# A change to a kernel

A Trainium2 kernel in raw Bass. Each change is traced through the code before it is run; then its result is given, and at the end why.

## The inputs

From the reference program:

~~~python
kernel_name = 'mk_gnn_resnorm_d2_gnn_r8_3e3e88'
~~~

The reference program's inputs, by name, type and shape:

~~~text
x: float32 [6250, 256]
src: int32 [200000]
dst: int32 [200000]
edge_attr_64: float32 [200000, 64]
edge_weight: float32 [200000]
L0_gnn_W_edge: float32 [64, 64]
L0_gnn_W_n2m: float32 [128, 256]
L0_gnn_Wq: float32 [128, 128]
L0_gnn_bq: float32 [128]
L0_gnn_Wk: float32 [128, 128]
L0_gnn_bk: float32 [128]
L0_gnn_Wv: float32 [128, 128]
L0_gnn_bv: float32 [128]
L0_gnn_We: float32 [128, 64]
L0_gnn_Wskip: float32 [128, 128]
L0_gnn_bskip: float32 [128]
L0_gnn_Wbeta: float32 [1, 384]
L0_gnn_W_m2n: float32 [256, 128]
L1_gnn_wq: float32 [256, 256]
L1_gnn_bq: float32 [256]
L1_gnn_wk: float32 [256, 256]
L1_gnn_bk: float32 [256]
L1_gnn_wv: float32 [256, 256]
L1_gnn_bv: float32 [256]
L1_gnn_ws: float32 [256, 256]
L1_gnn_bs: float32 [256]
L1_gnn_we: float32 [1, 1]
L1_gnn_be: float32 [1]
L1_gnn_g1: float32 [256]
L1_gnn_b1: float32 [256]
L1_gnn_g2: float32 [256]
L1_gnn_b2: float32 [256]
L1_gnn_w_ff1: float32 [256, 512]
L1_gnn_b_ff1: float32 [512]
L1_gnn_w_ff2: float32 [512, 256]
L1_gnn_b_ff2: float32 [256]
~~~

## The kernel

This version passes the check below. Parts that the changes do not touch are left out, as marked.

~~~python
from contextlib import ExitStack
import numpy as np
import concourse.bass as bass
from concourse import mybir
F32, BF16, I32 = mybir.dt.float32, mybir.dt.bfloat16, mybir.dt.int32
ALU = mybir.AluOpType
ACT = mybir.ActivationFunctionType
ENGINE = mybir.EngineType
AX = mybir.AxisListType
P = 128
N, E, D = 6250, 200000, 256
DM, DR, HEADS = 128, 64, 4
OUTC = DM // HEADS
NW = -(-N // P)
NP = NW * P
JT = 4
SUPER = JT * P
NS = -(-E // SUPER)
# ... lines 19 to 21 left out
NC = -(-(NS + NW - 1) // CH)
NPAIR = NC * CH
SG = -(-NS // P)
# ... lines 25 to 27 left out
OHS = 4
LEAD = 5
SUMMED = (((), (), (0,), (1, 2), (3,), (4, 5), (6,), (7,)),
          ((), (), (0,), (1,), (2, 3), (4,), (5, 6), (7,)))
ONE_HOTS = ((), (), (2, 3), (4,), (5, 6), (7,), (), ())
SLOTS = 2 * CH
# ... lines 34 to 39 stand in the diff
        eng.wait_ge(sem, value)
def stand_by(eng, gate, sem, value):
    if isinstance(value, int):
        after(eng, sem, value)
    else:
        eng.wait_ge(sem, value)
        eng.sem_inc(gate, 1)
def build(nc, a, out):
    ctx = ExitStack()
    with ctx:
        def sb(name, shape, dt=F32):
            return ctx.enter_context(nc.sbuf_tensor(name, shape, dt))
        def sem(name):
            return ctx.enter_context(nc.semaphore(name))
# ... lines 54 to 56 left out
        q0_d = dram("q0_d", (NW, P, DM))
        xr_d = dram("xr_d", (NW, P, DM))
# ... lines 59 to 63 left out
        ident = sb("ident", [P, P])
        iota_row = sb("iota_row", [P, P])
        iota_col = sb("iota_col", [P, 1])
        ones = sb("ones", [P, P])
        tri = sb("tri", [P, P])
# ... lines 69 to 73 left out
        w_n2m = sb("w_n2m", [P, 2, DM])
        w_qkvs = sb("w_qkvs", [P, 4 * DM])
        b_qkvs = sb("b_qkvs", [P, 4 * DM])
        w_edge = sb("w_edge", [DR, DR])
        w_et = sb("w_et", [DR, DM])
        w_c = sb("w_c", [P, DM])
        w_beta = sb("w_beta", [P, 3, DM])
        w_gate = sb("w_gate", [P, 2, DM])
# ... lines 82 to 93 left out
        sched = sb("sched", [P, SG, 3], I32)
        sched_w = sb("sched_w", [P, SG, 3], I32)
        sched_f = sb("sched_f", [P, SG, 3])
        n_win = sb("n_win", [P, SG])
        d_win = sb("d_win", [P, SG])
        start = sb("start", [P, SG])
        base_tab = sb("base_tab", [P, NPAIR])
        node_tab = sb("node_tab", [P, NPAIR])
        keep_tab = sb("keep_tab", [P, NPAIR])
        pair_tab = sb("pair_tab", [1, NPAIR, 4], I32)
        land_tab = sb("land_tab", [1, NPAIR, 2], I32)
        slot_tab = sb("slot_tab", [1, NPAIR], I32)
        start_tab = sb("start_tab", [1, SG * P], I32)
        src_all = sb("src_all", [P, NS * JT], I32)
        last_pair = sb("last_pair", [P, 4])
        last_int = sb("last_int", [1, P], I32)
        ps = ctx.enter_context(nc.psum_tensor("ps", [P, 8, 512], F32))
# ... lines 111 to 113 left out
        pair_no, t_of, w_of = [dst_row[b][:, 0:NPAIR].bitcast(F32) for b in range(3)]
        row_i, slot_i, even_i = (dst_row[3][0:1, 0:NPAIR], ea[0][0:1, 0:NPAIR].bitcast(I32),
                                 ea[1][0:1, 0:NPAIR].bitcast(I32))
        fresh, rest = ea[2][:, 0:NPAIR], ea[3][:, 0:NPAIR]
# ... lines 118 to 126 left out
        begun = oh_space[:, 0:SG * NPAIR].rearrange("p (g n) -> p g n", g=SG)
# ... lines 128 to 141 left out
        full = sb("full", [P, P])
# ... lines 143 to 159 left out
        msg_space = sb("msg", [P, OHS * JT * (DM + HEADS)])
        msg = [msg_space[:, b * JT * (DM + HEADS):(b + 1) * JT * (DM + HEADS)].rearrange("p (j n) -> p j n", j=JT)
               for b in range(OHS)]
        stepped = msg_space[:, 0:SG * NPAIR].rearrange("p (g n) -> p g n", g=SG)
# ... lines 164 to 166 left out
        def slot_buffers(*shape):
            bufs = []
            for b in range(U):
# ... lines 170 to 172 left out
                bufs.append(buf.rearrange("p (k n) -> p k n", n=shape[1]) if len(shape) == 2 else buf)
            return bufs
        def norm_buffers():
            return [slot_buffers(n) for n in (6, 2, 1, 1)]
        nrow, nacc, nsum, nres = slot_buffers(D), slot_buffers(D + 1), slot_buffers(D + 1), slot_buffers(D + 1)
        nT, nT2, nden = slot_buffers(4, P), slot_buffers(4, P), slot_buffers(HEADS)
        shared = list(used)
# ... lines 180 to 190 stand in the diff
        s_cst = sem("constants_and_windows_ready")
        s_start = sem("starts_ready")
        s_begun = sem("begun_and_last_ready")
        s_pairs = sem("pairs_and_last_ready")
        s_tab = sem("tables_ready")
        s_wcp, s_wc = sem("edge_weight_product"), sem("edge_weight_ready")
        s_phase = sem("phase_done")
        phases = [0]
        def end_phase(eng, n):
            eng.drain().then_inc(s_phase, 1)
            eng.wait_ge(s_phase, 5 * n)
        def held(ap, slot):
            return ap[:, bass.ds(slot, 1), :, :].rearrange("p o j n -> p (o j) n")
        def load_row(engine, ap, low=None, top=None, because=None):
# ... lines 205 to 209 left out
        def window(ap, w):
            return ap[bass.ds(w, 1)].rearrange("o p c -> (o p) c")
        def node_rows(ap, w):
            return ap[bass.ds(w * P, P), :]
        def slots(name):
            return [sem(f"{name}{b}") for b in range(U)]
        n0 = dict(load=slots("n0_loaded"), store=slots("n0_stored"), m=sem("n0_m"), mT=sem("n0_mT"),
                  big=sem("n0_projected"), kv=sem("n0_biased"))
        loaded = slots("n_loaded")
        n1 = dict(load=loaded, store=slots("n1_stored"), z=sem("n1_gate_sum"), en=sem("n1_gate_exp"),
                  mix=sem("n1_mixed"), tp=sem("n1_mixedT"), tc=sem("n1_mixedT_copied"), y=sem("n1_out"),
                  x1=sem("n1_x1"), xt=sem("n1_x1T"), xc=sem("n1_x1T_copied"),
                  q=sem("n1_qT"), qc=sem("n1_qT_copied"), qk=sem("n1_qk"), high=sem("n1_high"), low=sem("n1_low"), split=sem("n1_split"))
        def turns(b):
            return -(-(NW - b) // U)
        def loaded2(b, k):
            return 48 * (turns(b) + k)
        n2 = dict(load=loaded, store=slots("n2_stored"), mean=sem("n2_attention"), tp=sem("n2_T"),
# ... lines 228 to 231 left out
        roots2 = [(sem(f"n2_var{r}"), sem(f"n2_rstd{r}")) + tuple(bufs) for r, bufs in enumerate((norm_att, norm_ffn, norm_end))]
        def edge_sems(n):
# ... lines 234 to 236 left out
            s = {x: sem(f"l{n}_{x}") for x in names if n == 0 or x not in ("e", "added")}
            for x in ("gathered", "stored"):
                s[x] = [sem(f"l{n}_{x}{b}") for b in range(2)]
            return s
        s_l = [edge_sems(0), edge_sems(1)]
        for x in ("ld_row", "ld_q", "ld_ea"):
            s_l[0][x] = s_l[1][x] = [sem(f"{x}{b}") for b in range(PLACES)]
        s_kept = sem("sources_loaded_indices_kept")
        s_idx = [sem(f"ld_idx{st}") for st in range(CH)]
# ... lines 246 to 248 left out
        L0, L1 = Layer(), Layer()
        L0.s, L0.H, L0.D, L0.table, L0.q_d, L0.acc_d, L0.AW = s_l[0], HEADS, DM, kv_d, q0_d, acc0_d, DM + HEADS
        L1.s, L1.H, L1.D, L1.table, L1.q_d, L1.acc_d, L1.AW = s_l[1], 1, D, x1_d, q1_d, acc1_d, D + 1
        L0.oht, L0.qw = [b[:, 0:SUPER] for b in place], [b[:, SUPER:SUPER + DM] for b in place]
        L1.oht = [b[:, 0:HB].bitcast(BF16) for b in place]
        L1.qw = [b[:, HB:HB + 3 * (D + 1) // 2 + 1].bitcast(BF16)[:, 0:3 * (D + 1)] for b in place]
        L0.rows, L1.rows = kv_rows, x1_rows
        L0.summed, L1.summed = SUMMED
        L0.idx_before, L1.idx_before = 0, 16 * NC
        L0.loads_before, L1.loads_before = 0, 16 * NPAIR // PLACES
        L0.idx_sem, L1.idx_sem = s_idx, [s_idx[0]] * CH
        for L in (L0, L1):
            L.R = NI * L.H
        def chunks(eng, emit):
            emit(0, 0, True, False)
            for c in range(1, NC):
                emit(c, c % 2, True, True)
            emit(NC, NC % 2, False, True)
        def loads_done(L, c, st):
# ... lines 268 to 286 stand in the diff
                return ps[:, 2 * b, :]
            return ps[:, 2 * b:2 * b + 2, :].rearrange("p k n -> p (k n)")
        def e_ps(b):
            return ps[:, 2 * b + 1, :]
        def agg_ps(L, b):
            return ps[:, 4 + b, 0:L.AW]
        turn_ps = ps[:, 6, :]
        arr_ps, back_ps, so_ps = ps[:, 7, 0:P], ps[:, 7, P:P + 2 * NI], ps[:, 6, 3 * P:3 * P + HEADS]
# ... lines 295 to 329 stand in the diff
                def free_idx(c):
                    wait(s["masked"], c - 1)
                def load_idx(c, par, steps):
                    for st in steps:
                        wait(s_idx[st], 16 * c)
                        t = sp.value_load(pair_tab[0:1, CH * c + st, 0:1])
                        sp.dma_start(idx[par][:, st, :], a["idx"][bass.ds(t, 1)].rearrange("o p c -> (o p) c"))\
                          .then_inc(s_idx[st], 16)
                def keep_idx(c, par):
                    for st in range(CH):
                        wait(s_idx[st], 16 * (c + 1))
                    sp.dma_start(window(idx_d, c), idx[par][:, :, :].rearrange("p s j -> p (s j)")).then_inc(s_kept, 16)
                def load_idx_chunk(c, par):
                    wait(s_idx[0], L.idx_before + 16 * c)
                    sp.dma_start(idx[par][:, :, :].rearrange("p s j -> p (s j)"), window(idx_d, c)).then_inc(s_idx[0], 16)
# ... lines 345 to 370 left out
                def emit(c, par, scores, sums):
# ... lines 372 to 381 left out
                    for st in range(CH):
# ... lines 383 to 385 left out
                        if st == (1 if L is L0 else 2) and not last:
                            free_idx(c + 1)
                            if L is L0:
                                wait(s_kept, 16 * (c + 1))
# ... lines 390 to 396 left out
                for b in range(2):
                    sp.wait_ge(s["stored"][b], 16 * NPAIR // 2)
                sp.wait_ge(s_kept, 16 * (NC + 1))
            edge_loads(L0)
            end_phase(sp, 2)
            def n1_load(w, b, k):
                wait(n1["x1"], w - U + 1)
                sp.dma_start(nacc[b][:, 0:L0.AW], window(acc0_d, sp.value_load(last_int[0:1, bass.ds(w, 1)]))).then_inc(n1["load"][b], 16)
                sp.dma_start(nxr[b][:, :], window(xr_d, w)).then_inc(n1["load"][b], 16)
                sp.dma_start(nrow[b][:, :], node_rows(a["x"], w)).then_inc(n1["load"][b], 16)
            def n1_store_x1(w, b, k):
                wait(n1["x1"], w + 1)
                sp.dma_start(node_rows(x1_d, w), nres[b][:, 0:D]).then_inc(n1["store"][b], 16)
            def n1_store_q(w, b, k):
                wait(n1["split"], w + 1)
                sp.dma_start(window(q1_d, w).rearrange("p (k n) -> p k n", k=3), nq[b][:, :, :])\
# ... lines 413 to 419 stand in the diff
            def n2_load(w, b, k):
                wait(n2["tp"], w - U + 1)
                wait(n2["skip"], w - U + 1)
                wait(n2["load"][b], loaded2(b, k))
                sp.dma_start(nacc[b][:, :], window(acc1_d, sp.value_load(last_int[0:1, bass.ds(w, 1)]))).then_inc(n2["load"][b], 16)
                sp.dma_start(nrow[b][:, :], node_rows(x1_d, w)).then_inc(n2["load"][b], 16)
            def n2_load_again(w, b, k):
                wait(roots2[2][0], w - U + 1)
                wait(n2["load"][b], loaded2(b, k) + 32)
                sp.dma_start(nagain[b][:, :], node_rows(x1_d, w)).then_inc(n2["load"][b], 16)
            def n2_store(w, b, k):
                wait(n2["res"], w + 1)
                sp.dma_start(node_rows(out, w), nres[b][:, 0:D]).then_inc(n2["store"][b], 16)
            pipeline(sp, (n2_load, -2), (n2_load_again, 1), (n2_store, 6))
            for b in range(U):
                sp.wait_ge(n2["store"][b], 16 * turns(b))
        @block.gpsimd
        def _(pool):
# ... lines 438 to 440 left out
            pool.drain().then_inc(s_iota, 1)
# ... lines 442 to 470 left out
            for h in (HEADS, 1):
                pool.affine_select(out=sel_j[h][:, :], in_=sel_j[h][:, :], compare_op=ALU.is_ge, fill=0.0, base=h - 1,
                                   pattern=[[h, NI]], channel_multiplier=-1)
# ... lines 474 to 480 stand in the diff
                s = L.s
                summed = s["msg" if L is L0 else "agg"]
                starts = {}
                for t in range(NS):
# ... lines 485 to 491 stand in the diff
                    after(pool, s["gathered"][t % 2], 64 * (t // 2))
                    for j in range(JT):
                        pool.indirect_dma_start(
                            out=L.rows[:, t % SLOTS, j, 0:D], out_offset=None, in_=L.table,
                            in_offset=bass.IndirectOffsetOnAxis(ap=src_all[:, t * JT + j:t * JT + j + 1], axis=0))\
# ... lines 497 to 505 left out
            def n1_split(w, b, k):
# ... lines 507 to 509 left out
                pool.tensor_tensor(nq[b][:, 2, :], nlow[b][:, :], nq[b][:, 1, :], ALU.subtract).then_inc(n1["split"], 1)
# ... lines 511 to 516 left out
            def n2_skip(w, b, k):
                pool.wait_ge(n2["load"][b], loaded2(b, k) + 32)
                after(pool, roots2[0][0], w - U + 1)
                pool.tensor_tensor(nskip[b][:, :], nrow[b][:, :], rows1[:, BS, :], ALU.add).then_inc(n2["skip"], 1)
            def n2_x2_bias(w, b, k):
                pool.wait_ge(n2["x2"], w + 1)
                after(pool, roots2[1][0], w - U + 1)
                pool.tensor_tensor(nup[b][:, :], nx2[b][:, :], rows1[:, BF2, :], ALU.add).then_inc(n2["up"], 1)
            def n2_x1_bias(w, b, k):
                pool.wait_ge(n2["load"][b], loaded2(b, k + 1))
                pool.tensor_tensor(nagain[b][:, :], nagain[b][:, :], rows1[:, B2, :], ALU.add).then_inc(n2["end"], 1)
            pipeline(pool, (n2_skip, -1), (n2_x1_bias, 4), (n2_x2_bias, 2), (root(roots2[1]), 4), (root(roots2[0]), 1),
# ... lines 529 to 549 stand in the diff
                def spread_nodes(c, st):
                    c, st = c + st // CH, st % CH
                    g = CH * c + st
# ... lines 553 to 571 left out
                def messages(c, par, st):
                    wait(s["agg"], CH * c + st - OHS + 1)
                    act.activation(msg[st % OHS][:, :, :].rearrange("p j (h c) -> p j h c", h=HEADS)[:, :, :, OUTC],
                                   prob[par][:, st * JT:(st + 1) * JT, :], ACT.Copy).then_inc(s["msgp"], 1)
                def store(c, st):
# ... lines 577 to 579 left out
                    act.dma_start(window(L.acc_d, g), acc[st % ACCS][:, 0:L.AW]).then_inc(s["stored"][b], 16)
# ... lines 581 to 664 left out
            def n1_high(w, b, k):
                wait(n1["qk"], w + 1)
                act.activation(nq[b][:, 0, :], ps[:, 2 * b, 0:D + 1], ACT.Copy, scale=D ** -0.5).then_inc(n1["high"], 1)
# ... lines 668 to 685 left out
            pipeline(act, (n2_T, 0), (n2_gelu, 3), (n2_x2T, 2))
        @block.vector
        def _(v):
            v.wait_ge(s_iota, 1)
            v.tensor_scalar(ident[:, :], iota_row[:, :], iota_col[:, 0:1], None, ALU.is_equal)
# ... lines 691 to 777 stand in the diff
                slot = {}
                def first_node(c, par):
                    v.wait_ge(s["ld_row"][0], loads_done(L, c, 0))
                    v.tensor_tensor(rel_first[par][0:H, :], dst_row[0][0:H, 0:1], base_tab[0:H, bass.ds(CH * c, 1)],
                                    ALU.subtract).then_inc(s["first"], 1)
                def add_edges(c, par, st):
                    b = st % 2
                    kv = held(kv_rows, slot[CH * c + st]).rearrange("p j (m n) -> p j m n", m=2)
                    v.wait_ge(s["landed"], CH * c + st + 1)
                    v.wait_ge(s["e"], CH * c + st + 1)
                    v.tensor_tensor(kv, kv, e_ps(b).rearrange("p (j n) -> p j n", j=JT).unsqueeze(2)
                                    .to_broadcast([P, JT, 2, DM]), ALU.add).then_inc(s["added"], 1)
# ... lines 790 to 809 left out
                def mask(c, par):
                    for st in range(CH if L is L0 else 1):
                        v.wait_ge(L.idx_sem[st], L.idx_before + 16 * (c + 1))
                    dst = idx[par][:, :, 0:JT]
# ... lines 814 to 843 left out
                def scan_tiles(c, par):
# ... lines 845 to 850 left out
                    ends = (fwd[0:R, P - 1:P], bwd[0:R, 0:1], pen_r[0:R, 0:1], carry_r[0:R, 0:1])
# ... lines 852 to 882 left out
                def subtract(c, par):
# ... lines 884 to 1001 left out
            def n1_mean(w, b, k):
                v.wait_ge(n1["load"][b], 48 * (k + 1))
# ... lines 1004 to 1017 left out
            def n1_mix(w, b, k):
# ... lines 1019 to 1023 left out
                v.scalar_tensor_tensor(mixed[b], more_x[b], nz[b][:, 5:6], mean[b], ALU.mult, ALU.add)\
                 .then_inc(n1["mix"], 1)
            def n1_residual(w, b, k):
                v.wait_ge(n1["y"], w + 1)
# ... lines 1028 to 1034 stand in the diff
                v.wait_ge(n1["high"], w + 1)
                after(v, n1["split"], w - U + 1)
                v.scalar_tensor_tensor(nlow[b][:, :], ps[:, 2 * b, 0:D + 1], D ** -0.5, nq[b][:, 0, :],
                                       ALU.mult, ALU.subtract).then_inc(n1["low"], 1)
                yield
            pipeline(v, [(n1_norm, 3), (n1_mix, 1), (n1_mean, 0), (n1_residual, 2), (n1_low, 4)])
# ... lines 1041 to 1043 left out
            def n2_weights(w, b, k):
                v.wait_ge(n2["load"][b], loaded2(b, k) + 32)
# ... lines 1046 to 1048 left out
            def n2_mean(w, b, k):
                v.tensor_scalar(nsum[b][:, :], nacc[b][:, :], nden[b][:, 1:2], None, ALU.mult).then_inc(n2["mean"], 1)
# ... lines 1051 to 1070 left out
            def n2_norm2(w, b, k):
# ... lines 1072 to 1076 left out
                v.scalar_tensor_tensor(nend[b][:, :], nffn[b][:, :], rstd[b][:, 0:1], nagain[b][:, :], ALU.mult, ALU.add)
                yield from moments(nend[b][:, :], b, roots2[2])
            def n2_norm3(w, b, k):
                after(v, n2["store"][b], 16 * k)
                normal(nres[b][:, 0:D], nend[b][:, :], w, b, roots2[2]).then_inc(n2["res"], 1)
                yield
# ... lines 1083 to 1121 stand in the diff
                slot = {}
                def edge_keys(c, st):
                    c, st = c + st // CH, st % CH
                    g, b = CH * c + st, st % 2
                    if L is L0:
                        after(pe, s["added"], g - 1)
# ... lines 1128 to 1146 left out
                def bias_products(par, st):
                    if L is L1:
                        for j in range(JT):
                            n = st * JT + j
                            i = mm(qb_ps[par][:, 3 * n:3 * (n + 1)], L.oht[st % PLACES][:, j * P:(j + 1) * P],
                                   L.qw[st % PLACES][:, D::D + 1])
# ... lines 1153 to 1176 stand in the diff
                    pe.wait_ge(s["msg"], g + 1)
                    pe.wait_ge(s["msgp"], g + 1)
                    after(pe, s["acc"], g - 1)
                    summed = msg[st % OHS] if L is L0 else held(x1_rows, slot.pop(g))
                    for j in range(JT):
                        i = mm(agg_ps(L, b), oh[:, st % OHS, j, :], summed[:, j, :], j == 0, j == JT - 1)
# ... lines 1183 to 1260 left out
            def n2_T(w, b, k):
                pe.wait_ge(n2["mean"], w + 1)
                for m in range(4):
                    part = nsum[b] if m < 2 else nrow[b]
# ... lines 1265 to 1276 left out
            def n2_up(w, b, k):
                pe.wait_ge(n2["xc"], w + 1)
                for f in range(4):
                    for m in range(2):
                        i = mm(ps[:, 2 * b + 1, f * P:(f + 1) * P], w_f1[:, m, f * P:(f + 1) * P], nT[b][:, m, :],
                               m == 0, m == 1)
                i.then_inc(n2["u"], 1)
            def n2_down(w, b, k):
                pe.wait_ge(n2["g"], w + 1)
                for m in range(4):
# ... lines 1287 to 1293 stand in the diff
    def arr(v):
        return np.asarray(v)
    def halves(m):
        m = arr(m)
        return m.reshape(-1, P, m.shape[1]).transpose(1, 0, 2)
    x, src, dst = arr(x), arr(src), arr(dst)
# ... lines 1300 to 1308 left out
    before = np.full(EP, -1, dst.dtype)
# ... lines 1310 to 1312 left out
    sched = np.zeros((SG * P, 3), dst.dtype)
# ... lines 1314 to 1319 left out
    sched = sched.reshape(SG, P, 3).transpose(1, 0, 2)
    k1t = np.concatenate([arr(w["L1_gnn_wk"]).T, arr(w["L1_gnn_bk"])[:, None]], axis=1)
    arrays = {
        "xT": xp.T.reshape(2, P, NP).transpose(1, 0, 2), "x": xp, "idx": idx, "src": tiles(padded(src, 0)).transpose(1, 0, 2).reshape(P, NS * JT), "dst_row": dstp.reshape(NS, SUPER),
# ... lines 1324 to 1344 left out
~~~

## The check

Each version is built for the chip and then run in the instruction-level simulator with its race detector on. The run must end, and the outputs must be finite and agree with the reference within bounds. A version can fail by a data race, a semaphore race, a deadlock, NaN or inf, wrong values, a read of memory that it has not written, or a refusal by the build. The simulator fills memory that was never written with NaN and refuses most reads of bytes that still belong to an earlier tile.

## Change 1, to the kernel above

~~~diff
--- before.py
+++ after.py
@@ -34,6 +34,7 @@
 NO_NODE = 1 << 20
 BY_DVE = 2
 U = 4
+AT_COUNTS, AT_STARTS, AT_PAIRS, AT_LAST = 6, 14, 26, 38
 EPS = 1e-5
 def after(eng, sem, value):
     if not (isinstance(value, int) and value <= 0):
@@ -180,11 +181,16 @@
         nx, nh, nbig, nxr, nlow, nz = (slot_buffers(2, P), slot_buffers(D), slot_buffers(4 * DM), slot_buffers(DM),
                                        slot_buffers(D + 1), slot_buffers(8))
         norm_x1 = norm_buffers()
+        LB = 3
+        late = [msg_space[:, b * 640:(b + 1) * 640] for b in range(LB)]
+        lx = [t[:, 0:2 * P].rearrange("p (k n) -> p k n", n=P) for t in late]
+        lT, lq, lxr = [[t[:, k * P:(k + 1) * P] for t in late] for k in (2, 3, 4)]
         nq = [msg_space[:, b * 512:b * 512 + 512].bitcast(BF16)[:, 0:3 * (D + 1)].rearrange("p (k n) -> p k n", k=3) for b in range(U)]
         used[:] = shared
         nskip, natt, nx2, nup, nffn, nagain, nend = [slot_buffers(D) for _ in range(7)]
         norm_att, norm_ffn, norm_end = norm_buffers(), norm_buffers(), norm_buffers()
         s_w = sem("weights_loaded")
+        s_w0 = sem("first_weights_loaded")
         s_sched = sem("sched_loaded")
         s_iota = sem("iotas_ready")
         s_zst = sem("zeros_stored")
@@ -268,19 +274,27 @@
             return L.loads_before + 16 * (CH // PLACES * c + st // PLACES + 1)
         def more(c, st):
             return not (isinstance(c, int) and CH * c + st >= NPAIR)
-        def pipeline(eng, *items):
+        def late_turns(b):
+            return -(-(NW - b) // LB)
+        def late_loads(b, k):
+            return 16 * (turns(b) + k + 1)
+        def stored1(b, k):
+            return 32 * ((late_turns(b) if b < LB else 0) + k)
+        def pipeline(eng, *items, between=(), bufs=U):
             def step(n):
+                for part in between[n] if n in between else ():
+                    part()
                 for item in items:
                     at = []
                     for stage, lag in item if isinstance(item, list) else [item]:
                         if 0 <= n - lag < NW:
-                            k, b = divmod(n - lag, U)
+                            k, b = divmod(n - lag, bufs)
                             at.append(stage(n - lag, b, k))
                     while isinstance(item, list) and at:
                         at = [stage for stage in at if next(stage, "ended") != "ended"]
                         eng.drain()
             lags = [lag for item in items for stage, lag in (item if isinstance(item, list) else [item])]
-            for n in range(min(0, *lags), NW + max(lags)):
+            for n in range(min([0] + lags), NW + max(lags)):
                 step(n)
         def q_ps(L, b):
             if L.H == HEADS:
@@ -295,35 +309,45 @@
         qb_ps = [ps[:, 7, 208 + 3 * NI * b:208 + 3 * NI * (b + 1)] for b in range(2)]
         @block.sync
         def _(sp):
-            gate = sem("sp_gate")
             def wait(s, value):
-                stand_by(sp, gate, s, value)
-            sp.dma_start(sched[:, :, :], a["sched"]).then_inc(s_sched, 16)
+                after(sp, s, value)
+            first_loads = [
+                (w_n2m[:, :, :], a["w_n2m"]), (w_qkvs[:, :], a["w_qkvs"]),
+                (b_qkvs[:, :], a["b_qkvs"].partition_broadcast(P)),
+            ]
+            for dst, src in first_loads:
+                sp.dma_start(dst, src).then_inc(s_w0, 16)
+            assert len(first_loads) == N_FIRST
             loads = [
-                (w_n2m[:, :, :], a["w_n2m"]), (w_qkvs[:, :], a["w_qkvs"]), (w_edge[:, :], a["w_edge"]),
+                (w_edge[:, :], a["w_edge"]),
                 (w_et[:, :], a["w_et"]), (w_m2n[:, :], a["w_m2n"]), (w_q1[:, :, :], a["w_q1"]), (b_q1[:, :], a["b_q1"]),
                 (w_k1t[:, :, :], a["w_k1t"]), (w_v1[:, :, :], a["w_v1"]), (w_s1[:, :, :], a["w_s1"]),
                 (w_f1[:, :, :], a["w_f1"]), (b_f1[:, :], a["b_f1"]), (w_f2[:, :, :], a["w_f2"]),
-                (b_qkvs[:, :], a["b_qkvs"].partition_broadcast(P)),
                 (w_beta[:, :, :].rearrange("p k n -> p (k n)"), a["w_beta"].partition_broadcast(P)),
                 (rows1[:, :, :].rearrange("p k n -> p (k n)"), a["rows1"].partition_broadcast(P)),
                 (we_be[:, :], a["we_be"].partition_broadcast(P)),
             ]
-            for dst, src in loads:
-                sp.dma_start(dst, src).then_inc(s_w, 16)
-            assert len(loads) == N_WEIGHTS
-            sp.dma_start(src_all[:, :], a["src"]).then_inc(s_kept, 16)
+            def other_loads():
+                sp.dma_start(sched[:, :, :], a["sched"]).then_inc(s_sched, 16)
+                sp.dma_start(src_all[:, :], a["src"]).then_inc(s_kept, 16)
+                for dst, src in loads:
+                    sp.dma_start(dst, src).then_inc(s_w, 16)
+                assert len(loads) == N_WEIGHTS
             def n0_load(w, b, k):
                 wait(n0["m"], w - U + 1)
                 sp.dma_start(nx[b][:, :, :], a["xT"][:, :, bass.ds(w * P, P)]).then_inc(n0["load"][b], 16)
-            def n0_store_q(w, b, k):
-                wait(n0["kv"], w + 1)
-                sp.dma_start(window(q0_d, w), nbig[b][:, 0:DM]).then_inc(n0["store"][b], 16)
-            pipeline(sp, (n0_load, -3), (n0_store_q, 1))
-            for b in range(U):
-                sp.wait_ge(n0["store"][b], 48 * turns(b))
+            pipeline(sp, (n0_load, -3), between={1: [other_loads]})
+            sp.wait_ge(s_tab, 1)
+            def late_load(w, b, k):
+                wait(n0["m"], NW + w - LB + 1 if w >= LB else U * (turns(b) - 1) + b + 1)
+                sp.dma_start(lx[b], a["xT"][:, :, bass.ds(w * P, P)]).then_inc(n0["load"][b], 16)
+            def late_store(w, b, k):
+                wait(n0["kv"], NW + w + 1)
+                sp.dma_start(window(q0_d, w), lq[b]).then_inc(n1["store"][b], 16)
+            pipeline(sp, (late_load, -2), (late_store, 1), bufs=LB)
+            for b in range(LB):
+                sp.wait_ge(n1["store"][b], 32 * late_turns(b))
             sp.wait_ge(s_zst, 32)
-            sp.wait_ge(s_tab, 1)
             end_phase(sp, 1)
             def edge_loads(L):
                 s = L.s
@@ -413,7 +437,7 @@
                   .then_inc(n1["store"][b], 16)
             pipeline(sp, (n1_load, -1), (n1_store_x1, 3), (n1_store_q, 4))
             for b in range(U):
-                sp.wait_ge(n1["store"][b], 32 * turns(b))
+                sp.wait_ge(n1["store"][b], stored1(b, turns(b)))
             end_phase(sp, 3)
             edge_loads(L1)
             end_phase(sp, 4)
@@ -474,7 +498,10 @@
             pool.drain().then_inc(s_iota, 1)
             pool.dma_start(acc0_d[NPAIR], zero_rows[:, 0:L0.AW]).then_inc(s_zst, 16)
             pool.dma_start(acc1_d[NPAIR], zero_rows[:, 0:L1.AW]).then_inc(s_zst, 16)
-            end_phase(pool, 1)
+            pool.drain().then_inc(s_phase, 1)
+            for b in range(U):
+                pool.wait_ge(n0["store"][b], 16 * turns(b))
+            pool.wait_ge(s_tab, 1)
             pool.wait_ge(s_kept, 16)
             gate = sem("pool_gate")
             def gathers(L):
@@ -485,7 +512,7 @@
                     if t % 8 == LEAD - 1:
                         k = t - LEAD + 1
                         starts.update(zip(range(k, k + 8), load_row(ENGINE.Pool, start_tab[0:1, k:k + 8], 0, NPAIR)))
-                    if t >= LEAD:
+                    if t >= (SLOTS if L is L0 else LEAD):
                         stand_by(pool, gate, s["score"], starts[t - LEAD + 1])
                     if t >= SLOTS:
                         stand_by(pool, gate, summed, starts.pop(t - SLOTS + 1))
@@ -529,21 +556,28 @@
                      (root(roots2[2]), 5))
         @block.scalar
         def _(act):
-            gate = sem("act_gate")
             def wait(s, value):
-                stand_by(act, gate, s, value)
-            act.wait_ge(s_iota, 2)
-            act.wait_ge(s_wcp, 1)
-            act.activation(w_c[0:DR, :], ps[0:DR, 7, 0:DM], ACT.Copy).then_inc(s_wc, 1)
+                after(act, s, value)
+            def edge_weight():
+                act.wait_ge(s_iota, 2)
+                act.wait_ge(s_wcp, 1)
+                act.activation(w_c[0:DR, :], ps[0:DR, 7, 0:DM], ACT.Copy).then_inc(s_wc, 1)
             def n0_messagesT(w, b, k):
                 wait(n0["m"], w + 1)
                 wait(n0["big"], w - U + 1)
-                act.activation(nT[b][:, 0, :], ps[:, 2 * b, 0:P], ACT.Copy).then_inc(n0["mT"], 1)
+                act.activation(nT[b][:, 0, :], ps[:, b, 0:P], ACT.Copy).then_inc(n0["mT"], 1)
             def n0_store_kv(w, b, k):
                 wait(n0["kv"], w + 1)
                 act.dma_start(node_rows(kv_d, w), nres[b][:, 0:2 * DM]).then_inc(n0["store"][b], 16)
-                act.dma_start(window(xr_d, w), nxr[b][:, :]).then_inc(n0["store"][b], 16)
-            pipeline(act, (n0_messagesT, 0), (n0_store_kv, 1))
+            pipeline(act, (n0_messagesT, 0), (n0_store_kv, 2), between={AT_LAST: [edge_weight]})
+            def late_messagesT(w, b, k):
+                wait(n0["m"], NW + w + 1)
+                wait(n0["big"], NW + w - LB + 1)
+                act.activation(lT[b], ps[:, b, 0:P], ACT.Copy).then_inc(n0["mT"], 1)
+            def late_store_xr(w, b, k):
+                wait(n0["kv"], NW + w + 1)
+                act.dma_start(window(xr_d, w), lxr[b]).then_inc(n1["store"][b], 16)
+            pipeline(act, (late_messagesT, 0), (late_store_xr, 2), bufs=LB)
             end_phase(act, 1)
             def edge(L):
                 s = L.s
@@ -691,87 +725,97 @@
             v.tensor_scalar(tri[:, :], iota_row[:, :], iota_col[:, 0:1], None, ALU.is_gt)
             v.memset(ones[:, :], 1.0)
             v.drain().then_inc(s_cst, 1)
-            v.wait_ge(s_sched, 16)
-            v.tensor_scalar(sched_w[:, :, :], sched[:, :, :], 7, None, ALU.arith_shift_right)
-            v.drain()
-            v.tensor_copy(sched_f[:, :, :], sched_w[:, :, :])
-            v.drain()
-            v.tensor_tensor(n_win[:, :], sched_f[:, :, 1], sched_f[:, :, 0], ALU.subtract)
-            v.tensor_tensor(d_win[:, :], sched_f[:, :, 0], sched_f[:, :, 2], ALU.subtract)
-            v.drain()
-            v.tensor_scalar(n_win[:, :], n_win[:, :], 1.0, None, ALU.add)
-            v.tensor_scalar(d_win[:, :], d_win[:, :], -1.0, None, ALU.add)
-            v.drain().then_inc(s_cst, 1)
-            v.wait_ge(s_start, 1)
-            v.tensor_copy(start[:, :], ps[:, 0, 0:SG])
-            v.drain()
-            for gcol in range(SG):
-                v.tensor_scalar(begun[:, gcol, :], pair_no[:, :], start[:, gcol:gcol + 1], None, ALU.is_ge)
-                v.tensor_scalar(stepped[:, gcol, :], pair_no[:, :], start[:, gcol:gcol + 1], d_win[:, gcol:gcol + 1],
-                                ALU.is_ge, ALU.mult)
-            v.drain().then_inc(s_begun, 1)
-            v.wait_ge(s_pairs, 1)
-            v.tensor_scalar(t_of[:, :], ps[:, 1, 0:NPAIR], -1.0, float(NS - 1), ALU.add, ALU.min)
-            v.tensor_tensor(w_of[:, :], pair_no[:, :], ps[:, 2, 0:NPAIR], ALU.add)
-            v.drain()
-            v.tensor_scalar(w_of[:, :], w_of[:, :], float(NW), None, ALU.min)
-            v.drain()
-            v.tensor_copy(start_tab[0:1, :], ps[0:1, 4, 0:SG * P])
-            v.tensor_scalar(base_tab[:, :], w_of[:, :], float(P), None, ALU.mult)
-            v.tensor_scalar(node_tab[:, :], w_of[:, :], float(P), iota_col[:, 0:1], ALU.mult, ALU.add)
-            v.memset(keep_tab[:, 0:1], 0.0)
-            v.tensor_tensor(keep_tab[:, 1:NPAIR], w_of[:, 1:NPAIR], w_of[:, 0:NPAIR - 1], ALU.is_equal)
-            v.tensor_scalar(begun[:, 0, :], w_of[:, :], iota_col[:, 0:1], None, ALU.is_le)
-            v.tensor_scalar(begun[:, 1, :], w_of[:, :], iota_col[:, 0:1], None, ALU.is_equal)
-            v.drain()
-            v.tensor_reduce(last_pair[:, 0:2], begun[:, 0:2, :], AX.X, ALU.add)
-            v.drain()
-            v.tensor_scalar(last_pair[:, 2:3], last_pair[:, 0:1], float(-1 - NPAIR), None, ALU.add)
-            v.tensor_scalar(last_pair[:, 1:2], last_pair[:, 1:2], 1.0, None, ALU.min)
-            v.drain()
-            v.tensor_tensor(last_pair[:, 3:4], last_pair[:, 2:3], last_pair[:, 1:2], ALU.mult)
-            v.drain()
-            v.tensor_scalar(last_pair[:, 0:1], last_pair[:, 3:4], float(NPAIR), None, ALU.add)
-            v.drain().then_inc(s_begun, 1)
-            v.wait_ge(s_pairs, 2)
-            v.tensor_copy(last_int[:, :], ps[0:1, 3, 0:P])
-            v.drain().then_inc(s_tab, 1)
-            v.wait_ge(s_iota, 2)
-            t0, new = t_of[0:1, :], fresh[0:1, :]
-            v.tensor_copy(pair_tab[0:1, :, 0], t0)
-            v.tensor_scalar(pair_tab[0:1, :, 1], w_of[0:1, :], float(NW - 1), None, ALU.min)
-            v.memset(fresh[0:1, 0:1], 0.0)
-            v.tensor_tensor(fresh[0:1, 1:NPAIR], t_of[0:1, 1:NPAIR], t_of[0:1, 0:NPAIR - 1], ALU.is_equal)
-            v.tensor_scalar(rest[0:1, :], t0, -1.0, float(NS), ALU.mult, ALU.add)
-            v.tensor_copy(row_i, t0)
-            v.drain()
-            v.tensor_tensor(new, new, rest[0:1, :], ALU.mult)
-            v.tensor_scalar(slot_i, row_i, SLOTS - 1, None, ALU.bitwise_and)
-            v.tensor_scalar(even_i, row_i, 1, None, ALU.arith_shift_right)
-            v.drain()
-            v.tensor_tensor(pair_tab[0:1, :, 2], t0, new, ALU.add)
-            v.tensor_copy(slot_tab[0:1, :], slot_i)
-            v.tensor_scalar(land_tab[0:1, :, 0], even_i, 64.0, 64.0, ALU.mult, ALU.add)
-            v.tensor_scalar(row_i, row_i, 1.0, None, ALU.add)
-            v.drain()
-            v.tensor_scalar(row_i, row_i, 1, None, ALU.arith_shift_right)
-            v.drain()
-            v.tensor_scalar(land_tab[0:1, :, 1], row_i, 64.0, 64.0, ALU.mult, ALU.max)
-            v.drain()
-            v.wait_ge(s_w, 16 * N_WEIGHTS)
-            v.tensor_tensor(w_gate[:, 0, :], w_beta[:, 0, :], w_beta[:, 2, :], ALU.add)
-            v.tensor_tensor(w_gate[:, 1, :], w_beta[:, 1, :], w_beta[:, 2, :], ALU.subtract)
+            def window_counts():
+                v.wait_ge(s_sched, 16)
+                v.tensor_scalar(sched_w[:, :, :], sched[:, :, :], 7, None, ALU.arith_shift_right)
+                v.drain()
+                v.tensor_copy(sched_f[:, :, :], sched_w[:, :, :])
+                v.drain()
+                v.tensor_tensor(n_win[:, :], sched_f[:, :, 1], sched_f[:, :, 0], ALU.subtract)
+                v.tensor_tensor(d_win[:, :], sched_f[:, :, 0], sched_f[:, :, 2], ALU.subtract)
+                v.drain()
+                v.tensor_scalar(n_win[:, :], n_win[:, :], 1.0, None, ALU.add)
+                v.tensor_scalar(d_win[:, :], d_win[:, :], -1.0, None, ALU.add)
+                v.drain().then_inc(s_cst, 1)
+            def starts_of_steps():
+                v.wait_ge(s_start, 1)
+                v.tensor_copy(start[:, :], ps[:, 7, P:P + SG])
+                v.drain()
+                for gcol in range(SG):
+                    v.tensor_scalar(begun[:, gcol, :], pair_no[:, :], start[:, gcol:gcol + 1], None, ALU.is_ge)
+                    v.tensor_scalar(stepped[:, gcol, :], pair_no[:, :], start[:, gcol:gcol + 1], d_win[:, gcol:gcol + 1],
+                                    ALU.is_ge, ALU.mult)
+                v.drain().then_inc(s_begun, 1)
+            def pairs_of_steps():
+                v.wait_ge(s_pairs, 1)
+                v.tensor_scalar(t_of[:, :], ps[:, 5, 0:NPAIR], -1.0, float(NS - 1), ALU.add, ALU.min)
+                v.tensor_tensor(w_of[:, :], pair_no[:, :], ps[:, 6, 0:NPAIR], ALU.add)
+                v.drain()
+                v.tensor_scalar(w_of[:, :], w_of[:, :], float(NW), None, ALU.min)
+                v.drain()
+                v.tensor_copy(start_tab[0:1, :], ps[0:1, 4, 0:SG * P])
+                v.tensor_scalar(base_tab[:, :], w_of[:, :], float(P), None, ALU.mult)
+                v.tensor_scalar(node_tab[:, :], w_of[:, :], float(P), iota_col[:, 0:1], ALU.mult, ALU.add)
+                v.memset(keep_tab[:, 0:1], 0.0)
+                v.tensor_tensor(keep_tab[:, 1:NPAIR], w_of[:, 1:NPAIR], w_of[:, 0:NPAIR - 1], ALU.is_equal)
+                v.tensor_scalar(begun[:, 0, :], w_of[:, :], iota_col[:, 0:1], None, ALU.is_le)
+                v.tensor_scalar(begun[:, 1, :], w_of[:, :], iota_col[:, 0:1], None, ALU.is_equal)
+                v.drain()
+                v.tensor_reduce(last_pair[:, 0:2], begun[:, 0:2, :], AX.X, ALU.add)
+                v.drain()
+                v.tensor_scalar(last_pair[:, 2:3], last_pair[:, 0:1], float(-1 - NPAIR), None, ALU.add)
+                v.tensor_scalar(last_pair[:, 1:2], last_pair[:, 1:2], 1.0, None, ALU.min)
+                v.drain()
+                v.tensor_tensor(last_pair[:, 3:4], last_pair[:, 2:3], last_pair[:, 1:2], ALU.mult)
+                v.drain()
+                v.tensor_scalar(last_pair[:, 0:1], last_pair[:, 3:4], float(NPAIR), None, ALU.add)
+                v.drain().then_inc(s_begun, 1)
+            def last_pairs():
+                v.wait_ge(s_pairs, 2)
+                v.tensor_copy(last_int[:, :], ps[0:1, 4, 0:P])
+                v.wait_ge(s_iota, 2)
+                t0, new = t_of[0:1, :], fresh[0:1, :]
+                v.tensor_copy(pair_tab[0:1, :, 0], t0)
+                v.tensor_scalar(pair_tab[0:1, :, 1], w_of[0:1, :], float(NW - 1), None, ALU.min)
+                v.memset(fresh[0:1, 0:1], 0.0)
+                v.tensor_tensor(fresh[0:1, 1:NPAIR], t_of[0:1, 1:NPAIR], t_of[0:1, 0:NPAIR - 1], ALU.is_equal)
+                v.tensor_scalar(rest[0:1, :], t0, -1.0, float(NS), ALU.mult, ALU.add)
+                v.tensor_copy(row_i, t0)
+                v.drain()
+                v.tensor_tensor(new, new, rest[0:1, :], ALU.mult)
+                v.tensor_scalar(slot_i, row_i, SLOTS - 1, None, ALU.bitwise_and)
+                v.tensor_scalar(even_i, row_i, 1, None, ALU.arith_shift_right)
+                v.drain()
+                v.tensor_tensor(pair_tab[0:1, :, 2], t0, new, ALU.add)
+                v.tensor_copy(slot_tab[0:1, :], slot_i)
+                v.tensor_scalar(land_tab[0:1, :, 0], even_i, 64.0, 64.0, ALU.mult, ALU.add)
+                v.tensor_scalar(row_i, row_i, 1.0, None, ALU.add)
+                v.drain()
+                v.tensor_scalar(row_i, row_i, 1, None, ALU.arith_shift_right)
+                v.drain()
+                v.tensor_scalar(land_tab[0:1, :, 1], row_i, 64.0, 64.0, ALU.mult, ALU.max)
+                v.drain().then_inc(s_tab, 1)
+            def gate_weights():
+                v.wait_ge(s_w, 16 * N_WEIGHTS)
+                v.tensor_tensor(w_gate[:, 0, :], w_beta[:, 0, :], w_beta[:, 2, :], ALU.add)
+                v.tensor_tensor(w_gate[:, 1, :], w_beta[:, 1, :], w_beta[:, 2, :], ALU.subtract)
+            v.wait_ge(s_w0, 16 * N_FIRST)
             v.tensor_scalar(b_qkvs[:, 0:DM], b_qkvs[:, 0:DM], OUTC ** -0.5, None, ALU.mult)
             v.drain()
             def n0_bias(w, b, k):
                 v.wait_ge(n0["big"], w + 1)
-                after(v, n0["store"][b], 48 * k)
-                proj = ps[:, 2 * b + 1, :]
-                v.scalar_tensor_tensor(nbig[b][:, 0:DM], proj[:, 0:DM], OUTC ** -0.5, b_qkvs[:, 0:DM], ALU.mult, ALU.add)
-                v.tensor_tensor(nres[b][:, 0:2 * DM], proj[:, DM:3 * DM], b_qkvs[:, DM:3 * DM], ALU.add)
-                v.tensor_tensor(nxr[b][:, :], proj[:, 3 * DM:4 * DM], b_qkvs[:, 3 * DM:4 * DM], ALU.add)\
+                after(v, n0["store"][b], 16 * k)
+                v.tensor_tensor(nres[b][:, 0:2 * DM], ps[:, b, P:P + 2 * DM], b_qkvs[:, DM:3 * DM], ALU.add)\
                  .then_inc(n0["kv"], 1)
-            pipeline(v, (n0_bias, 1))
+            pipeline(v, (n0_bias, 1), between={AT_COUNTS: [window_counts], AT_STARTS: [starts_of_steps], AT_PAIRS: [pairs_of_steps],
+                                               AT_LAST: [last_pairs, gate_weights]})
+            def late_bias(w, b, k):
+                v.wait_ge(n0["big"], NW + w + 1)
+                after(v, n1["store"][b], 32 * k)
+                proj = ps[:, b, P:P + 2 * DM]
+                v.scalar_tensor_tensor(lq[b], proj[:, 0:DM], OUTC ** -0.5, b_qkvs[:, 0:DM], ALU.mult, ALU.add)
+                v.tensor_tensor(lxr[b], proj[:, DM:2 * DM], b_qkvs[:, 3 * DM:4 * DM], ALU.add).then_inc(n0["kv"], 1)
+            pipeline(v, (late_bias, 1), bufs=LB)
             end_phase(v, 1)
             def edge(L):
                 s, H, R = L.s, L.H, L.R
@@ -1028,7 +1072,7 @@
                 v.tensor_tensor(nh[b][:, :], nrow[b][:, :], ps[:, 2 * b + 1, 0:D], ALU.add)
                 yield from moments(nh[b][:, :], b, roots1[0])
             def n1_norm(w, b, k):
-                after(v, n1["store"][b], 32 * k)
+                after(v, n1["store"][b], stored1(b, k) if k else 0)
                 normal(nres[b][:, 0:D], nh[b][:, :], w, b, roots1[0]).then_inc(n1["x1"], 1)
                 yield
             def n1_low(w, b, k):
@@ -1083,39 +1127,55 @@
             pipeline(v, [(n2_forward, 4), (n2_mean, 0), (n2_norm1, 2), (n2_norm2, 5), (n2_norm3, 6), (n2_weights, -1), (n2_attended, 1)])
         @block.tensor
         def _(pe):
-            gate = sem("pe_gate")
             def mm(out_, lhsT, rhs, first=True, last=True):
                 return pe.matmul(out_, lhsT=lhsT, rhs=rhs, start=first, stop=last)
-            pe.wait_ge(s_cst, 2)
-            for gcol in range(SG):
-                for m in range(gcol + 1):
-                    i = mm(ps[:, 0, gcol:gcol + 1], tri[:, :] if m == gcol else ones[:, :], n_win[:, m:m + 1],
-                           m == 0, m == gcol)
-            i.then_inc(s_start, 1)
-            pe.wait_ge(s_begun, 1)
-            for gcol in range(SG):
-                mm(ps[0:1, 4, gcol * P:(gcol + 1) * P], start[:, gcol:gcol + 1], ident[:, :])
-            for bank, part in ((1, begun), (2, stepped)):
+            def window_counts():
+                pe.wait_ge(s_cst, 2)
                 for gcol in range(SG):
-                    i = mm(ps[:, bank, 0:NPAIR], ones[:, :], part[:, gcol, :], gcol == 0, gcol == SG - 1)
-            i.then_inc(s_pairs, 1)
-            pe.wait_ge(s_w, 16 * N_WEIGHTS)
-            mm(ps[0:DR, 7, 0:DM], w_edge[:, :], w_et[:, :]).then_inc(s_wcp, 1)
-            pe.wait_ge(s_begun, 2)
-            mm(ps[0:1, 3, 0:P], last_pair[:, 0:1], ident[:, :]).then_inc(s_pairs, 1)
-            pe.wait_ge(s_tab, 1)
-            pe.wait_ge(s_wc, 1)
+                    for m in range(gcol + 1):
+                        i = mm(ps[:, 7, P + gcol:P + gcol + 1], tri[:, :] if m == gcol else ones[:, :], n_win[:, m:m + 1],
+                               m == 0, m == gcol)
+                i.then_inc(s_start, 1)
+            def pairs_of_steps():
+                pe.wait_ge(s_begun, 1)
+                for gcol in range(SG):
+                    mm(ps[0:1, 4, gcol * P:(gcol + 1) * P], start[:, gcol:gcol + 1], ident[:, :])
+                for bank, part in ((5, begun), (6, stepped)):
+                    for gcol in range(SG):
+                        i = mm(ps[:, bank, 0:NPAIR], ones[:, :], part[:, gcol, :], gcol == 0, gcol == SG - 1)
+                i.then_inc(s_pairs, 1)
+            def last_pairs():
+                pe.wait_ge(s_w, 16 * N_WEIGHTS)
+                mm(ps[0:DR, 7, 0:DM], w_edge[:, :], w_et[:, :]).then_inc(s_wcp, 1)
+                pe.wait_ge(s_begun, 2)
+                mm(ps[0:1, 4, 0:P], last_pair[:, 0:1], ident[:, :]).then_inc(s_pairs, 1)
             def n0_messages(w, b, k):
                 pe.wait_ge(n0["load"][b], 16 * (k + 1))
-                after(pe, n0["mT"], w - U + 1)
+                after(pe, n0["kv"], w - U + 1)
                 for m in range(2):
-                    i = mm(ps[:, 2 * b, 0:P], w_n2m[:, m, :], nx[b][:, m, :], m == 0, m == 1)
+                    i = mm(ps[:, b, 0:P], w_n2m[:, m, :], nx[b][:, m, :], m == 0, m == 1)
                 i.then_inc(n0["m"], 1)
             def n0_project(w, b, k):
                 pe.wait_ge(n0["mT"], w + 1)
-                after(pe, n0["kv"], w - U + 1)
-                mm(ps[:, 2 * b + 1, :], nT[b][:, 0, :], w_qkvs[:, :]).then_inc(n0["big"], 1)
-            pipeline(pe, (n0_messages, 0), (n0_project, 1))
+                mm(ps[:, b, P:P + 2 * DM], nT[b][:, 0, :], w_qkvs[:, DM:3 * DM]).then_inc(n0["big"], 1)
+            pe.wait_ge(s_w0, 16 * N_FIRST)
+            pipeline(pe, (n0_messages, 0), (n0_project, 1),
+                     between={AT_COUNTS + 2: [window_counts], AT_PAIRS - 2: [pairs_of_steps], AT_LAST: [last_pairs]})
+            pe.wait_ge(s_tab, 1)
+            pe.wait_ge(s_wc, 1)
+            def late_messages(w, b, k):
+                pe.wait_ge(n0["load"][b], late_loads(b, k))
+                after(pe, n0["kv"], NW + w - LB + 1)
+                for m in range(2):
+                    i = mm(ps[:, b, 0:P], w_n2m[:, m, :], lx[b][:, m, :], m == 0, m == 1)
+                i.then_inc(n0["m"], 1)
+            def late_project(w, b, k):
+                pe.wait_ge(n0["mT"], NW + w + 1)
+                for m in (0, 3):
+                    at = P + m % 2 * DM
+                    i = mm(ps[:, b, at:at + DM], lT[b], w_qkvs[:, m * DM:(m + 1) * DM])
+                i.then_inc(n0["big"], 1)
+            pipeline(pe, (late_messages, 0), (late_project, 1), bufs=LB)
             end_phase(pe, 1)
             def edge(L):
                 s, H, R = L.s, L.H, L.R
@@ -1153,24 +1213,24 @@
                         if st != 1:
                             i.then_inc(s["q"], 1)
                 def turn(c):
-                    stand_by(pe, gate, s["masked"], c + 1)
+                    after(pe, s["masked"], c + 1)
                     sc = biased[:, :, 0:H].rearrange("p n h -> p (n h)") if H == HEADS else biased[:, :, 0]
                     pn = pen[:, :, 0:H].rearrange("p n h -> p (n h)") if H == HEADS else pen[:, :, 0]
                     pe.transpose(turn_ps[0:R, 0:P], sc, ident[:, :])
                     pe.transpose(turn_ps[0:R, P:2 * P], pn, ident[:, :]).then_inc(s["turned"], 1)
                 def arrange(c):
-                    stand_by(pe, gate, s["ends"], c + 1)
+                    after(pe, s["ends"], c + 1)
                     mm(arr_ps[0:H, :], sel_h[H][0:R, :], spread[0:R, :, :].rearrange("p m n -> p (m n)"))\
                         .then_inc(s["arranged"], 1)
                 def carry_back(c):
-                    stand_by(pe, gate, s["carries"], c + 1)
+                    after(pe, s["carries"], c + 1)
                     mm(back_ps[0:R, :], sel_ht[H][0:H, 0:R], carry[0:H, :, :].rearrange("p m n -> p (m n)"))\
                         .then_inc(s["spreadback"], 1)
                 def turn_back(c):
-                    stand_by(pe, gate, s["full"], c + 1)
+                    after(pe, s["full"], c + 1)
                     pe.transpose(turn_ps[:, 2 * P:2 * P + R], full[0:R, :], ident[0:R, 0:R]).then_inc(s["fullT"], 1)
                 def shrink_first(c):
-                    stand_by(pe, gate, s["so_in"], c + 1)
+                    after(pe, s["so_in"], c + 1)
                     mm(so_ps[:, 0:H], first_oh[0:H, :], shrink_d[0:H, 0:H]).then_inc(s["so"], 1)
                 def back(c, par, st):
                     g, b = CH * c + st, st % 2
@@ -1287,7 +1347,8 @@
                     i = mm(ps[:, 2 * b, 0:D], nT2[b][:, m, :], w_f2[:, m, :], m == 0, m == 3)
                 i.then_inc(n2["f"], 1)
             pipeline(pe, (n2_T, 0), (n2_up, 3), (n2_lin, 0), (n2_down, 3), (n2_x2T, 2))
-N_WEIGHTS = 17
+N_WEIGHTS = 14
+N_FIRST = 3
 def kernel(x, src, dst, edge_attr_64, edge_weight, **w):
     import concourse.bacc as bacc
     from concourse.bass_utils import run_bass_kernel_spmd
~~~

### Trace

1. Hunks in order.
- Constants `AT_COUNTS, AT_STARTS, AT_PAIRS, AT_LAST = 6, 14, 26, 38`.
- Late buffers `lx, lT, lq, lxr` in `msg_space`, `LB = 3`, 640 columns each; new semaphore `s_w0`.
- `pipeline` gains `between` and `bufs`; helpers `late_turns`, `late_loads`, `stored1`.
- SP: loads split into three first loads and 14 others; a second pass loads x again and stores q.
- The n1 store total becomes `stored1`.
- Pool: phase 1 increments `s_phase` without waiting for it, then waits on `n0["store"]` and `s_tab`; L0 drops the score waits for t = 5..15.
- ACT: `edge_weight` moves to step 38; the main pass stores kv only; a late pass handles xr.
- DVE: table work is split over the steps; `s_tab` moves to its end; `n0_bias` handles k and v, `late_bias` handles q and skip.
- `n1_norm` uses `stored1`.
- PE: messages and projection share bank b (0..3); tables use banks 4 to 7; a late pass uses banks 0..2.
- `N_WEIGHTS = 14`, `N_FIRST = 3`.

2. Counts. NW = 49, NS = 391, SG = 4. The list `loads` has 11 plain entries and 3 broadcast ones, so 14. `first_loads` has 3. Both asserts hold. `min([0] + lags)` and `n in between` work with the default `()`.

3. Can the interleaved tables deadlock? DVE step 6 raises `s_cst` to 2 and needs `s_sched`, loaded by SP at its step 1. PE step 8 waits for `s_cst` 2; it has then issued messages 7, which needs only kv of 3. DVE step 14 waits for `s_start`, from PE step 8. PE step 24 waits for `s_begun` 1 from DVE step 14. DVE step 26 waits for `s_pairs` 1 from PE step 24. PE step 38 waits for `s_w` and `s_begun` 2, both reachable. ACT step 38 waits for `s_wcp`, and PE step 38 needs nothing from ACT beyond mT of 36. Every wait points to earlier work, so there is no cycle.

4. Table banks. Bank 7 columns 128.. hold the starts, read by DVE before `s_begun` 1; PE overwrites bank 7 only after that wait at step 24. Bank 4 is reused for `last_pair` after `s_begun` 2, which follows the `start_tab` copy and a drain. Each pair of accesses has its semaphore.

5. Main pass in one bank. Messages(w) waits for `n0["kv"]` at w-3, so DVE is done with w-4. Projection(w) waits for mT at w+1, so ACT has read columns 0:128 before PE writes columns 128:384. `start=True` clears bits over the whole bank, but each group is complete before the next begins. `n0_bias` waits for `16 * k`, one store per turn now. This pass is ordered.

6. `msg_space`. `stepped` uses the front of it and the late buffers 1920 of 2112 columns. SP waits for `s_tab` 1 before `late_load`; DVE raises it after `s_pairs`, which PE raised after reading `stepped`. No overlap remains.

7. Late load semaphores. For w = 0, 1, 2 SP waits for m at 49, 46, 47, the last main trip of each slot; for w = 3 the wait is 49+3-2 = 50. PE waits for `16 * (turns(b) + k + 1)`: slot 0 gives 224 after 13 main loads. Right. Stores: two per late trip on `n1["store"][b]`, waited as `32 * k`; totals are 32 times 17, 16, 16. `stored1` continues from these and gives 0 for b = 3; k = 0 skips the wait, after SP has already waited for the totals before phase 1. Closed.

8. Pool ahead of the phase. It waits for all kv stores (`16 * turns(b)`), which transitively follow all main reads of the node buffers, and for `s_tab` and src. The late pass uses only `msg_space`. The placement of `kv_rows`, the node buffers and `zero_rows` is left out. Pool's phase 2 increment needs later sums from the other engines, so it cannot stand in for a missing phase 1 increment. For t = 5..15 the slots have no earlier occupant in L0; from t = 16 `summed` guards reuse, and `starts[12]` exists since t = 12.

9. Where the passes join: who still uses the bank when late trip w starts? PE's line is `after(pe, n0["kv"], NW + w - LB + 1)`. For w = 1 the value is 48, and bank 1 was last used by main trip 45: covered. For w = 2 it is 49, last user 46: covered. For w = 0 it is 47, but bank 0 was last used by main trip 48 (48 mod 4 = 0), which is over only at kv 49. The wait lets PE start with trips 47 and 48 still unread.

10. Does another wait supply kv 49? The load wait of 224 depends on SP, which waits for `s_tab` (DVE step 38) and m at 49, which is messages(48), before projection(48). `s_wc` is from ACT step 38. PE order adds projection(48), yet DVE's `n0_bias(48)` reads its output afterwards. So `late_messages(0)` writes `ps[:, 0, 0:P]` while DVE may be reading `ps[:, 0, P:P + 2 * DM]`.

11. Same bytes? No: columns 0:128 against 128:384. ACT's read of columns 0:128 ended before projection(48). The later `late_project(0)`, which does overwrite DVE's columns, waits for mT 50; ACT raises that only after `n0_store_kv(48)` waited for kv 49, so that one is ordered. What remains is a TensorE write and a VectorE read in one bank and the same quadrants. The Trainium skill states that such a pair collides even at disjoint columns, and that PSUM must be guarded by bank and quadrant.

12. Is it close in time? Late load 0 is issued after messages(48) and takes about 2 µs. `n0_bias(48)` must wait for mT, the projection, and store(44), itself a DMA of about 2 µs issued after kv 45, the same level that releases messages(48). The two meet in the same interval, and nothing holds either back.

13. Remaining places. `late_bias` reads banks after `big`; late messages from w = 3 wait for the kv of w-3: exact. Main results in `nres` are stored before reuse.

14. Weighing. Tables, counters and the reuse of `msg_space` close on printed lines. The one open access is late trip 0 in bank 0, released at kv 47 instead of 49. The forecast is a PSUM bank conflict; a pass is left if the detector compares only bytes or the read finishes before the load lands.

Verdict before the run: it fails with a data race (chance of passing: 38 in 100).

### Result

The version failed with a data race.

~~~text
PsumBankConflict: PSUM bank conflict (core 0): PE WRITE(ps) and the earlier DVE READ(ps) both use PSUM bank 0, partitions 0-31, and nothing orders them: the earlier instruction is DVE instruction #101 and engine PE is only synchronized with DVE instructions through #99.
Prior Instruction I-79995 : DVE TensorTensor wait:S[n0_stored0]>=192 out=[dt.float32@rows_set+1540:[[16448, 128], [1, 256]]] in=[dt.float32@ps_set+128:[[4096, 128], [1, 256]], dt.float32@b_qkvs_set+128:[[512, 128], [1, 256]]] op=AluOpType.add  update:S[n0_biased]++1
Current Instruction I-120658 :  PE Matmult wait:S[n0_biased]>=47 out=[dt.float32@ps_set:[[4096, 128], [1, 128]]] in=[dt.float32@msg_set:[[2112, 128], [1, 128]], dt.float32@w_n2m_set:[[256, 128], [1, 128]]] start_tensor_calc=True stop_tensor_calc=False tile_size=(128, 128) tile_position=(0, 0) 
~~~

## Trying a fix

Steps 9 to 11 found it: PE's wait `n0_biased>=47` is `late_messages(0)` in bank 0, while DVE's read (`n0_stored0>=192`, 16 * 12) is `n0_bias(48)`, finished only at kv 49. Late trips 0 to 2 must wait for at least `NW`; printed later waits already do.

~~~diff
--- before.py
+++ after.py
@@ -1166,5 +1166,5 @@
             def late_messages(w, b, k):
                 pe.wait_ge(n0["load"][b], late_loads(b, k))
-                after(pe, n0["kv"], NW + w - LB + 1)
+                after(pe, n0["kv"], max(NW, NW + w - LB + 1))
                 for m in range(2):
                     i = mm(ps[:, b, 0:P], w_n2m[:, m, :], lx[b][:, m, :], m == 0, m == 1)
~~~

PE now starts no late trip before kv 49, so every main bank read is over; from trip 3 the value stays 50 and up. DVE's trip 48 needs only PE's earlier projection and an ACT store already due, so no cycle arises. Risks are in left-out lines: where `zero_rows` and the node buffers lie relative to Pool's early gathers, and whether Pool's late store waits cover every reuse. A pass is likely. Chance of passing: 83 in 100.

The patched version passed the check.

The run confirms that raising the wait to 49 closes the conflict; the patched version was not run on a chip. It cures the fault, giving up only the overlap of the messages of late trips 0 and 1 with the last main trips of `n0_bias`. "Late trips 0 to 2 must wait for at least `NW`" is false: trips 1 and 2 need only 46 and 47, but PE's queue order holds them behind trip 0 anyway. The forecast's risks in left-out lines did not show.

## Why change 1 failed

A wait that steps back by the new buffer count, `LB`, finds a bank's last user only from late trip 3 on, where that user is a late trip. The first three trips follow a pass that cycles by `U`. Before the change one pass used these banks with one count, and `end_phase` stood behind it.

A chip could be harmed: the Trainium skill's PSUM page says a TensorE write and a VectorE access in one bank and quadrant raise `PSUM_COLLISION` even at disjoint columns, with wrong reads. Whether they overlap in time is not run.

The trace in hindsight. Step 9 decided it: "For w = 0 it is 47, but bank 0 was last used by main trip 48". Steps 10 and 11 then ruled out other orderings and reduced the pair to a shared bank. One escape in step 14 did not hold: a read that finishes first is no pass, since the checker objects that nothing orders the two.

The result settles step 14's other doubt: the checker compares banks, not only bytes. Step 12's overlap in time was an estimate and stays not run. Step 8 rested partly on left-out placements; the patched version left them as they were and passed, so no second fault showed in the check.

To carry over. Where a second loop reuses PSUM banks with a different buffer count, compute the wait of its first trips from the earlier loop's last user of each bank, since a formula that steps back by the new count can fall short.
